# A change to a kernel

A Trainium2 kernel in Tile for eight cores. Each change is traced through the code before it is run; then its result is given, and at the end why.

## The reference

~~~python
import numpy as np
import jax
import jax.numpy as jnp
def _softmax(x, axis=-1):
    return jax.nn.softmax(x, axis=axis)
def _gelu(x):
    return jax.nn.gelu(x, approximate=True)
def _silu(x):
    return jax.nn.silu(x)
def _sigmoid(x):
    return jax.nn.sigmoid(x)
def _layernorm(x, axis=-1, eps=1e-5):
    m = jnp.mean(x, axis=axis, keepdims=True)
    v = jnp.var(x, axis=axis, keepdims=True)
    return (x - m) / jnp.sqrt(v + eps)
def _scatter_add(tgt, idx, src, axis=0):
    return tgt.at[idx].add(src)
def _segment_sum(src, seg, n):
    return jax.ops.segment_sum(src, seg, n)
kernel_name = 'mk_adj_resnorm_d2_adj_256_1b742d'
def setup_float32(seed: int = 0):
    np.random.seed(seed)
    _w = jnp.asarray
    def _rec_inputs():
        import jax
        import jax.numpy as jnp
        _gk = jax.random.key(0)
        x = -0.0005207 + 1.001 * jax.random.normal(jax.random.fold_in(_gk, 1), (8192, 256), jnp.float32)
        _a = jax.random.bernoulli(jax.random.fold_in(_gk, 2), 0.00390625, (8192, 8192))
        _af = _a.astype(jnp.float32)
        _af = _af * jax.random.uniform(jax.random.fold_in(_gk, 3), (8192, 8192), jnp.float32, 0.05, 0.999999)
        adj = _af
        return x, adj
    x, adj = _rec_inputs()
    def _L0_gnn_setup():
        import jax, jax.numpy as jnp
        import numpy as np
        N = 8192
        D = 256
        DENSITY = 0.02
        key = jax.random.key(0)
        k1, k2, k3, k4 = jax.random.split(key, 4)
        inputs = jax.random.normal(k1, (N, D), dtype=jnp.float32)
        vals = jax.random.uniform(k2, (N, N), dtype=jnp.float32, minval=0.1, maxval=1.0)
        mask = jax.random.uniform(k3, (N, N), dtype=jnp.float32) < DENSITY
        adj = jnp.where(mask, vals, 0.0)
        H_v = 0.1 * jax.random.normal(k4, (D, 1), dtype=jnp.float32)
        return {'inputs': inputs, 'adj': adj, 'H_v': H_v}
    _L0_gnn_all = _L0_gnn_setup()
    _L0_gnn_in = {k: v for k, v in _L0_gnn_all.items() if k in ('H_v', )}
    del _L0_gnn_all
    def _L1_gnn_setup():
        import jax, jax.numpy as jnp
        import numpy as np
        N = 8192
        D_IN = 256
        D_OUT = 256
        key = jax.random.key(0)
        k1, k2, k3 = jax.random.split(key, 3)
        x = jax.random.normal(k1, (N, D_IN), dtype=jnp.float32)
        adj = jax.random.uniform(k2, (N, N), dtype=jnp.float32)
        W = jax.random.normal(k3, (D_OUT, D_IN), dtype=jnp.float32) * (1.0 / np.sqrt(D_IN))
        return {'x': x, 'adj': adj, 'W': W}
    _L1_gnn_all = _L1_gnn_setup()
    _L1_gnn_in = {k: v for k, v in _L1_gnn_all.items() if k in ('W', )}
    del _L1_gnn_all
    return {
        "x": x,
        "adj": adj,
        "L0_gnn_H_v": _L0_gnn_in["H_v"],
        "L1_gnn_W": _L1_gnn_in["W"],
    }
def reference_float32(x, adj, L0_gnn_H_v, L1_gnn_W):
    import jax
    import jax.numpy as jnp
    def _L0_gnn_ref(inputs, adj, H_v):
        import jax, jax.numpy as jnp
        import numpy as np
        N = 8192
        D = 256
        DENSITY = 0.02
        scores = jnp.squeeze(inputs @ H_v, -1)
        mask = adj != 0.0
        logits = adj * scores[None, :]
        neg = jnp.asarray(jnp.finfo(logits.dtype).min, logits.dtype)
        logits = jnp.where(mask, logits, neg)
        m = jnp.max(logits, axis=1, keepdims=True)
        e = jnp.where(mask, jnp.exp(logits - m), 0.0)
        s = jnp.sum(e, axis=1, keepdims=True)
        weights = e / jnp.where(s > 0, s, 1.0)
        return weights @ inputs
    def _L1_gnn_ref(x, adj, W):
        import jax, jax.numpy as jnp
        import numpy as np
        N = 8192
        D_IN = 256
        D_OUT = 256
        A_hat = adj + jnp.eye(adj.shape[0], dtype=adj.dtype)
        d_inv_sqrt = jnp.sum(A_hat, axis=1) ** (-0.5)
        A_norm = d_inv_sqrt[:, None] * A_hat * d_inv_sqrt[None, :]
        support = x @ W.T
        out = A_norm @ support
        return jax.nn.relu(out)
    x = _layernorm(x + _L0_gnn_ref(x, adj, L0_gnn_H_v), axis=-1)
    x = _layernorm(x + _L1_gnn_ref(x, adj, L1_gnn_W), axis=-1)
    return x
_drawn_inputs = setup_float32
def setup_float32(seed=0):
    import zlib
    import numpy as np
    out = dict(_drawn_inputs(seed))
    spreads = {}
    factors = {}
    for name, (base, spread) in spreads.items():
        noise = np.random.default_rng([zlib.crc32(name.encode()), seed]).standard_normal(out[name].shape)
        drawn = base * np.exp(spread * noise) if base else spread * noise
        out[name] = jnp.asarray(drawn.astype(out[name].dtype))
    for name, factor in factors.items():
        out[name] = (out[name] * factor).astype(out[name].dtype)
    return out
def setup_inputs():
    return {k: jnp.asarray(v).astype(jnp.bfloat16) for k, v in setup_float32(0).items()}
def reference(**inputs):
    out = reference_float32(**{k: v.astype(jnp.float32) for k, v in inputs.items()})
    return jax.tree.map(lambda v: v.astype(jnp.bfloat16), out)
~~~

## The kernel

This version passes the check below.

~~~python
import contextlib
import concourse.bass as bass
from concourse import mybir
BF = mybir.dt.bfloat16
F32 = mybir.dt.float32
ALU = mybir.AluOpType
ACT = mybir.ActivationFunctionType
GROUPS = [list(range(8))]
ORDER = [(0, r) for r in range(8)] + [(1, r) for r in (5, 6, 7, 0, 1, 2, 3, 4)]
LAG = 4
WARM = {32: 4, 33: 6, 34: 6, 35: 4}
NE = 7
S_MAX = 20.0
SUM_MIN, SUM_MAX = 1e-20, 1e30
O_T = 0
O_OWN = O_T + 16 * 8192
O_Y0 = O_OWN + 4096
O_NAT = O_Y0 + 16512
O_X = O_NAT + 4 * 4096
O_E = O_X + 3 * 4128
O_M = O_E + NE * 2048
O_END = O_M + 3 * 4096
def input_shard_spec():
    return {"adj": (("core_a", "core_b", "hbm"), None)}
def kernel(tc, ins, outs):
    nc = tc.nc
    x, adj, hv, w = ins["x"], ins["adj"], ins["L0_gnn_H_v"], ins["L1_gnn_W"]
    out = outs[0]
    adj_v = adj[:, :].rearrange("(t a h) (r q k) -> h r q a t k", t=16, a=32, h=2, r=8, q=4)
    x_v = x[:, :].rearrange("(r q c b e) d -> r q b c (e d)", r=8, q=4, c=4, b=32, e=2)
    x_first = x[0:1024, :].rearrange("(q c b e) d -> c q b (e d)", q=4, c=4, b=32, e=2)
    out_v = out[:, :].rearrange("(r q c b e) d -> e c q b r d", r=8, q=4, c=4, b=32, e=2)
    with contextlib.ExitStack() as stack:
        stack.enter_context(tc.manual_schedule())
        mem = stack.enter_context(tc.tile_pool(name="mem", bufs=1))
        ps = stack.enter_context(tc.tile_pool(name="ps", bufs=4, space=bass.MemoryType.PSUM))
        at = [O_END]
        def small(shape, dt, name):
            size = 2 if dt == BF else 4
            for n in shape[1:]:
                size *= n
            t = mem.tile(shape, dt, name=name, offset=at[0])
            at[0] += (size + 31) // 32 * 32
            return t
        T = {}
        for n, hr in enumerate(ORDER):
            if n < 15:
                T[hr] = mem.tile([128, 4, 16, 32, 2], BF, name=f"T{n}", offset=O_T + 8192 * n)
        own = mem.tile([128, 4, 2, 256], BF, name="own", offset=O_OWN)
        wt = small([128, 2, 256], BF, "wt")
        ident = small([128, 128], BF, "ident")
        ones = small([128, 1], BF, "ones")
        mhalf = small([128, 4], F32, "mhalf")
        eps = small([128, 1], F32, "eps")
        warm = small([128, 1], F32, "warm")
        s0 = small([128, 8], F32, "s0")
        s0_c = small([128, 8], F32, "s0_c")
        s_c = small([128, 64], F32, "s_c")
        s_loc = small([128, 8], F32, "s_loc")
        s_all = small([128, 8, 8], F32, "s_all")
        hv_t = small([128, 2], BF, "hv_t")
        yl0 = small([128, 4, 258], BF, "yl0")
        dk = [small([128, 2, 4], F32, f"dk{h}") for h in range(2)]
        deg1 = small([128, 4], F32, "deg1")
        okl = small([128, 8], F32, "okl")
        ok_all = small([128, 8, 8], F32, "ok_all")
        okm = small([128, 2], F32, "okm")
        bad = small([128, 1], BF, "bad")
        flag = small([1, 1], mybir.dt.int32, "flag")
        hv_b = mem.tile([128, 256], BF, name="hv_b", offset=O_Y0)
        w_sb = mem.tile([128, 2, 256], BF, name="w_sb", offset=O_Y0 + 512)
        ots = [mem.tile([128, 4, 2, 128], BF, name=f"ot{b}", offset=O_Y0 + 1536 + 2048 * b) for b in range(2)]
        prods = [mem.tile([128, 256], F32, name=f"prod{k}", offset=O_Y0 + 5632 + 1024 * k) for k in range(8)]
        xbuf = [mem.tile([128, 4, 516], BF, name=f"xs{i}", offset=O_X + 4128 * i) for i in range(3)]
        def lhs(t, c, e, v):
            return t[:, c].rearrange("p (v u) a e -> p v e (u a)", v=4)[:, v, e]
        class Post:
            def __init__(self, h, acc, z, xt, yl, tag, extra_deg, rows, dk, n=""):
                self.rows, self.dk = rows, dk
                self.h, self.acc, self.z, self.xt, self.yl, self.tag, self.extra = h, acc, z, xt, yl, tag, extra_deg
                self.mv = small([128, 4, 2], F32, f"mv{h}{n}")
                self.pw = small([128, 2, 4], F32, f"pw{h}{n}")
                self.st = small([128, 4, 8], F32, f"st{h}{n}")
                self.pt, self.py = {}, {}
            def sums(self, v):
                acc, st, pw = self.acc[v], self.st, self.pw
                nc.vector.tensor_scalar(
                    out=st[:, v, 0:1], in0=acc[:, 0:1], scalar1=acc[:, 257:258], scalar2=1e-30, op0=ALU.add, op1=ALU.max
                )
                more = self.extra[:, v : v + 1] if self.extra is not None else 1.0
                nc.vector.tensor_scalar(
                    out=pw[:, v // 2, v % 2 : v % 2 + 1], in0=acc[:, 258:259], scalar1=more, scalar2=None, op0=ALU.add
                )
            def recip(self, p):
                for v in (2 * p, 2 * p + 1):
                    nc.vector.reciprocal(out=self.st[:, v, 1:2], in_=self.st[:, v, 0:1])
            def mix(self, v):
                nc.vector.scalar_tensor_tensor(
                    out=self.z[:, v, :], in0=self.acc[v][:, 1:257], scalar=self.st[:, v, 1:2],
                    in1=self.rows[:, v, self.h, :], op0=ALU.mult, op1=ALU.add,
                )
            def mix_act(self, v):
                nc.scalar.activation(
                    out=self.z[:, v, :], in_=self.acc[v][:, 1:257], func=ACT.Copy, scale=self.st[:, v, 1:2]
                )
            def mix_add(self, v):
                nc.gpsimd.tensor_tensor(
                    out=self.z[:, v, :], in0=self.z[:, v, :], in1=self.rows[:, v, self.h, :], op=ALU.add
                )
            def stats(self, v):
                nc.vector.bn_stats(out=self.st[:, v, 2:8], in_=self.z[:, v, :])
            def aggr(self, p):
                for v in (2 * p, 2 * p + 1):
                    nc.vector.bn_aggr(out=self.mv[:, v, :], in_=self.st[:, v, 2:8])
            def check(self):
                ok, total = okl[:, 4 * self.h : 4 * self.h + 4], self.st[:, :, 0]
                nc.vector.tensor_scalar(out=ok, in0=total, scalar1=SUM_MAX, scalar2=None, op0=ALU.is_le)
                nc.vector.scalar_tensor_tensor(out=ok, in0=total, scalar=SUM_MIN, in1=ok, op0=ALU.is_ge, op1=ALU.mult)
            def power(self, p):
                nc.vector.tensor_scalar(
                    out=self.pw[:, p, 2:4], in0=self.mv[:, 2 * p : 2 * p + 2, 1], scalar1=1e-5, scalar2=None, op0=ALU.add
                )
            def power_root(self, p):
                nc.gpsimd.tensor_tensor(out=self.dk[:, p], in0=self.pw[:, p], in1=mhalf[:], op=ALU.pow)
            def norm_act(self, v):
                st = self.st[:, v]
                nc.vector.scalar_tensor_tensor(
                    out=st[:, 2:3], in0=self.mv[:, v, 0:1], scalar=-1.0, in1=self.dk[:, v // 2, 2 + v % 2 : 3 + v % 2],
                    op0=ALU.mult, op1=ALU.mult,
                )
            def norm_act2(self, v):
                st = self.st[:, v]
                nc.scalar.activation(
                    out=self.rows[:, v, self.h, :], in_=self.z[:, v, :], func=ACT.Identity, bias=st[:, 2:3],
                    scale=self.dk[:, v // 2, 2 + v % 2 : 3 + v % 2],
                )
            def norm(self, v):
                nc.vector.tensor_scalar(
                    out=self.rows[:, v, self.h, :], in0=self.z[:, v, :], scalar1=self.mv[:, v, 0:1],
                    scalar2=self.dk[:, v // 2, 2 + v % 2 : 3 + v % 2], op0=ALU.subtract, op1=ALU.mult,
                )
            def flip(self, p):
                self.pt[p] = ps.tile([128, 2, 2, 128], BF, name=f"pt{self.h}", tag=self.tag)
                for j in range(2):
                    v = 2 * p + j
                    for ic in range(2):
                        nc.tensor.transpose(
                            self.pt[p][:, j, ic, :], self.rows[:, v, self.h, ic * 128 : ic * 128 + 128], ident[:]
                        )
            def copy(self, p, eng):
                src = self.pt[p][:].rearrange("p v i r -> p (v i r)")
                dst = self.xt[:, 2 * p : 2 * p + 2].rearrange("p v d -> p (v d)")
                if eng is nc.scalar:
                    nc.scalar.activation(out=dst, in_=src, func=ACT.Copy)
                else:
                    nc.vector.tensor_copy(out=dst, in_=src)
            def weigh(self, p):
                self.py[p] = ps.tile([128, 2, 256], F32, name=f"py{self.h}", tag=self.tag)
                for j in range(2):
                    for ic in range(2):
                        nc.tensor.matmul(
                            self.py[p][:, j, :], lhsT=self.xt[:, 2 * p + j, ic * 128 : ic * 128 + 128], rhs=wt[:, ic, :],
                            start=(j == 0 and ic == 0), stop=(j == 1 and ic == 1),
                        )
            def scale(self, v, eng):
                src, d = self.py[v // 2][:, v % 2, :], self.dk[:, v // 2, v % 2 : v % 2 + 1]
                if eng is nc.scalar:
                    nc.scalar.activation(out=self.yl[:, v, 0:256], in_=src, func=ACT.Copy, scale=d)
                else:
                    nc.vector.tensor_scalar(out=self.yl[:, v, 0:256], in0=src, scalar1=d, scalar2=None, op0=ALU.mult)
        nats = {}
        def load_nat(m):
            if m >= 32:
                return
            h, r = ORDER[m // 2]
            nat = mem.tile([128, 8, 256], BF, name="nat", tag="nat", bufs=4, offset=O_NAT)
            nats[m] = nat
            for q in range(4):
                nc.sync.dma_start(
                    out=nat[32 * q : 32 * q + 32], in_=adj_v[h, r, q, :, 8 * (m % 2) : 8 * (m % 2) + 8, :]
                )
        def flip_nat(m):
            if m >= 32:
                return
            hr, th = ORDER[m // 2], m % 2
            if hr not in T:
                T[hr] = mem.tile([128, 4, 16, 32, 2], BF, name="T15", offset=O_T + 8192 * 15)
            nc.vector.transpose(
                out=T[hr][:].rearrange("p c (v u) a e -> p c v u (a e)", v=4).bitcast(F32)[:, :, :, 2 * th : 2 * th + 2, :],
                in_=nats.pop(m)[:].bitcast(F32).rearrange("p (u v) (c b) -> p c v u b", u=2, c=4),
            )
        def load_x(n):
            if n in (8, 9, 10) or n >= 16:
                return
            for q in range(4):
                nc.sync.dma_start(out=xbuf[n % 3][32 * q : 32 * q + 32, :, 2:514], in_=x_v[ORDER[n][1], q])
        first_cm = tc.collective(replica_groups=GROUPS, shared_outs=[s_all[:]], sems=1)
        first_cc = first_cm.__enter__()
        nc.sync.dma_start(out=xbuf[0][:, 0, 2:514], in_=x_first[0])
        nc.gpsimd.dma_start(out=hv_b[:], in_=hv[:, :].rearrange("d o -> o d").to_broadcast([128, 256]))
        load_nat(0)
        load_nat(1)
        pid = nc.sync.partition_id()
        x_own_v = x[bass.ds(pid * 1024, 1024), :].rearrange("(q c b e) d -> q b c (e d)", q=4, c=4, b=32, e=2)
        own_f = own[:].rearrange("p c e d -> p c (e d)")
        for q in range(4):
            nc.sync.dma_start(out=own_f[32 * q : 32 * q + 32], in_=x_own_v[q])
        load_nat(2)
        load_nat(3)
        load_x(1)
        nc.vector.memset(ident[:], 1.0)
        nc.gpsimd.affine_select(
            out=ident[:], in_=ident[:], compare_op=ALU.is_equal, fill=0.0, base=0,
            pattern=[[-1, 128]], channel_multiplier=1,
        )
        nc.vector.memset(ones[:], 1.0)
        nc.vector.memset(mhalf[:], -0.5)
        nc.vector.memset(eps[:], 1e-5)
        nc.gpsimd.memset(yl0[:, :, 256:258], 1.0)
        for xb in xbuf:
            nc.gpsimd.memset(xb[:, :, 0:2], 1.0)
            nc.gpsimd.memset(xb[:, :, 514:516], 1.0)
        for c in range(1, 4):
            nc.gpsimd.dma_start(out=xbuf[0][:, c, 2:514], in_=x_first[c])
        nc.gpsimd.dma_start(out=hv_t[:], in_=hv[:, :].rearrange("(i p) o -> p (i o)", p=128))
        nc.scalar.activation(out=warm[:], in_=eps[:], func=ACT.Exp)
        def score0(c):
            for e in range(2):
                nc.vector.scalar_tensor_tensor(
                    out=prods[2 * c + e][:], in0=xbuf[0][:, c, 2 + 256 * e : 258 + 256 * e], scalar=1.0, in1=hv_b[:],
                    op0=ALU.mult, op1=ALU.mult, accum_out=s0[:, 2 * c + e : 2 * c + e + 1],
                )
            nc.vector.tensor_scalar(
                out=s0_c[:, 2 * c : 2 * c + 2], in0=s0[:, 2 * c : 2 * c + 2], scalar1=S_MAX, scalar2=-S_MAX,
                op0=ALU.min, op1=ALU.max,
            )
        def own_flip(half):
            po = ps.tile([128, 4, 2, 128], BF, name="po", tag="B")
            for j in range(4):
                c, e = 2 * half + j // 2, j % 2
                for ic in range(2):
                    nc.tensor.transpose(po[:, j, ic, :], own[:, c, e, ic * 128 : ic * 128 + 128], ident[:])
            return po
        def own_copy(half, po):
            nc.scalar.activation(
                out=ots[half][:].rearrange("p j i r -> p (j i r)"), in_=po[:].rearrange("p j i r -> p (j i r)"),
                func=ACT.Copy,
            )
        def own_score(pso, half):
            for j in range(4):
                for ic in range(2):
                    nc.tensor.matmul(
                        pso[:, 4 * half + j : 4 * half + j + 1], lhsT=ots[half][:, j, ic, :], rhs=hv_t[:, ic : ic + 1],
                        start=(half == 0 and j == 0 and ic == 0), stop=(half == 1 and j == 3 and ic == 1),
                    )
        def w_flip():
            for ic in range(2):
                pt = ps.tile([128, 256], BF, name="ptw", tag="B")
                for oc in range(2):
                    nc.tensor.transpose(pt[:, oc * 128 : oc * 128 + 128], w_sb[:, oc, ic * 128 : ic * 128 + 128], ident[:])
                nc.scalar.activation(out=wt[:, ic, :], in_=pt[:], func=ACT.Copy)
        E, M, accs = {}, {}, {}
        def mask(g, half):
            if g >= 16:
                return
            m_sb = mem.tile([128, 2, 1024], BF, name="m_sb", tag="m", bufs=3, offset=O_M)
            M[g, half] = m_sb
            nc.vector.tensor_scalar(
                out=m_sb[:].rearrange("p c f -> p (c f)"),
                in0=T[ORDER[g]][:, 2 * half : 2 * half + 2].rearrange("p c t a e -> p (c t a e)"),
                scalar1=0.0, scalar2=None, op0=ALU.not_equal,
            )
        def exps(i):
            g, c = i // 4, i % 4
            h, r = ORDER[g]
            e_sb = mem.tile([128, 16, 32, 2], BF, name="e_sb", tag="e", bufs=NE, offset=O_E)
            E[i] = e_sb
            ev = e_sb[:].rearrange("p t a e -> p (t a) e")
            tv = T[h, r][:, c].rearrange("p t a e -> p (t a) e")
            for e in range(2):
                k = 8 * r + 2 * c + e
                sc = s0_c[:, k : k + 1] if g == 0 else s_c[:, k : k + 1]
                nc.scalar.activation(out=ev[:, :, e], in_=tv[:, :, e], func=ACT.Exp, scale=sc)
        def clear(i):
            g, c = i // 4, i % 4
            ef = E[i][:].rearrange("p t a e -> p (t a e)")
            eng = nc.vector if c % 2 == 0 else nc.gpsimd
            eng.tensor_tensor(out=ef, in0=ef, in1=M[g, c // 2][:, c % 2, :], op=ALU.mult)
        def mms(i):
            g, c = i // 4, i % 4
            h, r = ORDER[g]
            if i % 32 == 0:
                accs[h] = [ps.tile([128, 512], F32, name=f"acc{h}{v}", tag="AB"[h]) for v in range(4)]
            accumulate(h, r, c, accs[h], xbuf[g % 3], E[i], i % 32 == 0, i % 32 == 31, h == 0)
        def accumulate(h, r, c, acc, xs, ex, begin, end, all_degs):
            for e in range(2):
                first, fresh, last = begin and e == 0, begin and e == 1, end and e == 1
                for v in range(4):
                    le = ex[:].rearrange("p (v u) a e -> p v e (u a)", v=4)[:, v, e]
                    nc.tensor.matmul(
                        acc[v][:, e : 257 if fresh else e + 257], lhsT=le,
                        rhs=xs[:, c, 1 + 257 * e : 258 + 257 * e - fresh], start=first, stop=False,
                    )
                    if fresh:
                        nc.tensor.matmul(acc[v][:, 257:258], lhsT=le, rhs=ones[:], start=False, stop=False)
                    if all_degs or e == 1:
                        nc.tensor.matmul(
                            acc[v][:, 258:259], lhsT=lhs(T[h, r], c, e, v), rhs=ones[:], start=False, stop=last,
                        )
        def keep_warm(n):
            for k in range(n):
                nc.tensor.matmul(
                    accs[1][k % 4][:, 260:512], lhsT=ident[:], rhs=wt[:, k % 2, 0:252], start=False, stop=False
                )
        box = {}
        pacc = {}
        def part1_h1(lo, hi):
            for idx in range(lo, hi):
                nc_, v = idx // 4, idx % 4
                g, c = 8 + nc_ // 4, nc_ % 4
                if v not in pacc:
                    pacc[v] = ps.tile([128, 512], F32, name=f"pacc{v}", tag="A")
                r = ORDER[g][1]
                nc.tensor.matmul(
                    pacc[v][:, 0:257], lhsT=lhs(T[1, r], c, 0, v), rhs=box["y0"][:, r, c, 0:257],
                    start=nc_ == 0, stop=nc_ == 31,
                )
        bacc = []
        def part1_h0(lo, hi):
            if lo == 0:
                for b in range(2):
                    pb = ps.tile([128, 2, 256], F32, name=f"bacc{b}", tag="A")
                    bacc.append(pb)
                    for j in range(2):
                        nc.tensor.matmul(pb[:, j, :], lhsT=ident[:], rhs=yl0[:, 2 * b + j, 0:256], start=j == 0, stop=False)
            for idx in range(lo, hi):
                rc, v = idx // 4, idx % 4
                r, c = rc // 4, rc % 4
                nc.tensor.matmul(
                    bacc[v // 2][:, v % 2, :], lhsT=lhs(T[0, r], c, 0, v), rhs=box["y0"][:, r, c, 0:256],
                    start=False, stop=(rc == 31 and v % 2 == 1),
                )
        bg = []
        def begin_post0():
            z0 = mem.tile([128, 4, 256], F32, name="z0", offset=O_T + 8192 * 15)
            xt0 = mem.tile([128, 4, 256], BF, name="xt0", offset=O_T + 8192 * 15 + 4096)
            p = box["p0"] = Post(0, accs[0], z0, xt0, yl0, "A", None, own, dk[0])
            bg.extend([
                lambda: p.sums(0),
                lambda: p.sums(1),
                lambda: p.recip(0),
                lambda: p.sums(2),
                lambda: p.sums(3),
                lambda: p.recip(1),
                lambda: p.mix(0),
                lambda: p.mix(1),
                lambda: p.stats(0),
                lambda: p.stats(1),
                lambda: p.aggr(0),
                lambda: p.power(0),
                lambda: p.power_root(0),
                lambda: p.check(),
                lambda: p.norm_act(0),
                lambda: p.norm_act(1),
                lambda: p.stats(2),
                lambda: p.stats(3),
                lambda: p.aggr(1),
                lambda: p.power(1),
                lambda: p.power_root(1),
                lambda: None,
                lambda: None,
                lambda: None,
                lambda: p.norm(2),
                lambda: p.norm(3),
            ])
        def run_bg(n):
            for _ in range(n):
                if bg:
                    bg.pop(0)()
        def open_y0():
            box["y0"] = mem.tile([128, 8, 4, 258], BF, name="y0", offset=O_Y0)
            box["cm"] = tc.collective(replica_groups=GROUPS, shared_outs=[box["y0"][:]], sems=1)
            box["cc"] = box["cm"].__enter__()
        def send_y0():
            cc, y0 = box["cc"], box["y0"]
            inc = cc.remote_dma_broadcast_einops(
                y0[:].rearrange("p r c d -> p r (c d)"), yl0[:].rearrange("p c d -> p (c d)"),
                remote_sem=cc.sems[0], repeat="R p f -> S p R f",
            )
            cc.wait_inc(cc.sems[0], inc, acquire=[y0[:]])
            box["cm"].__exit__(None, None, None)
        P0 = 32 + LAG
        PF = P0 + 7
        PY = PF + 11
        sched = {
            P0: [begin_post0],
            P0 + 3: [lambda: box["p0"].mix_act(2), lambda: box["p0"].mix_act(3)],
            P0 + 4: [lambda: box["p0"].mix_add(2), lambda: box["p0"].mix_add(3)],
            PF: [lambda: box["p0"].norm_act2(0), lambda: box["p0"].norm_act2(1), lambda: box["p0"].flip(0)],
            PF + 1: [open_y0, lambda: box["p0"].flip(1)],
            PF + 2: [lambda: box["p0"].copy(0, nc.scalar)],
            PF + 3: [lambda: box["p0"].copy(1, nc.scalar), lambda: box["p0"].weigh(0)],
            PF + 4: [lambda: box["p0"].weigh(1)],
            PF + 5: [lambda: box["p0"].scale(0, nc.scalar), lambda: box["p0"].scale(1, nc.scalar)],
            PF + 6: [lambda: box["p0"].scale(2, nc.scalar), lambda: box["p0"].scale(3, nc.scalar), send_y0],
        }
        late = {}
        fill = [0]
        def filler(i):
            if i < PY or fill[0] >= 128:
                return
            hi = min(128, 128 * (i - PY + 1) // (64 - PY))
            part1_h1(fill[0], hi)
            fill[0] = hi
        score0(0)
        flip_nat(0)
        score0(1)
        flip_nat(1)
        load_nat(4)
        load_nat(5)
        load_x(2)
        nc.sync.dma_start(out=w_sb[:], in_=w[:, :].rearrange("(oc o) i -> o oc i", o=128))
        mask(0, 0)
        score0(2)
        mm_done = []
        for i in range(64 + LAG):
            g, c = i // 4, i % 4
            for f in sched.get(i, ()):
                f()
            if i < 64:
                exps(i)
            if 0 < i <= 4:
                clear(i - 1)
            if i == 1:
                score0(3)
            if i < 64 and c % 2 == 0 and i > 0:
                m = 2 * (g + 1) + c // 2
                for n in (2, 3) if i == 2 else (m,):
                    flip_nat(n)
                    load_nat(n + 4)
                run_bg(1)
            if 4 < i <= 64:
                clear(i - 1)
                run_bg(1)
            if i < 64:
                if c == 1:
                    mask(g, 1)
                if c == 3:
                    mask(g + 1, 0)
            run_bg(2)
            if i == 1:
                po = [own_flip(0), own_flip(1)]
                for b in range(2):
                    own_copy(b, po[b])
            for u in range(len(mm_done), max(i - LAG, min(i - 2, 1)) + 1):
                mms(u)
                mm_done.append(u)
                if u in WARM:
                    keep_warm(WARM[u])
            if i == 2:
                pso = ps.tile([128, 8], F32, name="pso", tag="B")
                for b in range(2):
                    own_score(pso, b)
                nc.scalar.activation(out=s_loc[:], in_=pso[:], func=ACT.Copy)
                inc = first_cc.remote_dma_broadcast_einops(
                    s_all[:], s_loc[:], remote_sem=first_cc.sems[0], repeat="R p f -> S p R f"
                )
                first_cc.wait_inc(first_cc.sems[0], inc, acquire=[s_all[:]])
                first_cm.__exit__(None, None, None)
            if i == 3:
                nc.vector.tensor_scalar(
                    out=s_c[:], in0=s_all[:].rearrange("p r f -> p (r f)"), scalar1=S_MAX, scalar2=-S_MAX,
                    op0=ALU.min, op1=ALU.max,
                )
            if i == 8:
                w_flip()
            if i == 12:
                nc.vector.tensor_tensor(
                    out=prods[0][:, 0:64], in0=s_all[:].rearrange("p r f -> p (r f)"), in1=s_c[:], op=ALU.is_equal
                )
                nc.vector.tensor_reduce(out=okm[:, 0:1], in_=prods[0][:, 0:64], op=ALU.min, axis=mybir.AxisListType.X)
            if c == 3 and g >= 1:
                load_x(g + 2)
            filler(i)
            for f in late.get(i, ()):
                f()
            if i == 64:
                p1b = mem.tile([128, 4, 256], F32, name="p1b", offset=O_M + 8192)
                for v in range(4):
                    nc.vector.tensor_scalar(
                        out=deg1[:, v : v + 1], in0=pacc[v][:, 256:257], scalar1=1.0, scalar2=None, op0=ALU.add
                    )
                    nc.scalar.activation(out=p1b[:, v, :], in_=pacc[v][:, 0:256], func=ACT.Copy)
        z1 = mem.tile([128, 4, 256], F32, name="z1", offset=O_M)
        y1 = mem.tile([128, 8, 1024], BF, name="y1", offset=O_NAT)
        xt1 = mem.tile([128, 4, 256], BF, name="xt1", offset=O_X + 2 * 4128)
        yl1 = mem.tile([128, 4, 256], BF, name="yl1", offset=O_X + 2 * 4128 + 2048)
        p1a = mem.tile([128, 4, 256], F32, name="p1a", offset=O_M + 4096)
        y1h = y1[:].rearrange("p r (k f) -> p k r f", k=2)
        ylh = yl1[:].rearrange("p (k c) d -> p k (c d)", k=2)
        p = Post(1, accs[1], z1, xt1, yl1, "B", deg1, own, dk[1])
        for k in range(2):
            p.sums(2 * k)
            p.sums(2 * k + 1)
            p.recip(k)
            p.mix(2 * k)
            p.mix(2 * k + 1)
            p.stats(2 * k)
            p.stats(2 * k + 1)
            p.aggr(k)
            p.power(k)
            p.power_root(k)
        for v in range(4):
            p.norm(v)
        p.check()
        with tc.collective(replica_groups=GROUPS, shared_outs=[y1[:], ok_all[:]], sems=3) as cc:
            part1_h0(0, 42)
            for k in range(2):
                lo = (42, 66)[k]
                eng = (nc.scalar, nc.vector)[k]
                p.flip(k)
                part1_h0(lo, lo + 6)
                p.copy(k, eng)
                p.weigh(k)
                part1_h0(lo + 6, lo + 24)
                p.scale(2 * k, nc.scalar)
                p.scale(2 * k + 1, nc.vector)
                inc = cc.remote_dma_broadcast_einops(
                    y1h[:, k], ylh[:, k], remote_sem=cc.sems[k], repeat="R p f -> S p R f"
                )
                cc.wait_inc(cc.sems[k], inc, acquire=[y1h[:, k]])
            inc = cc.remote_dma_broadcast_einops(ok_all[:], okl[:], remote_sem=cc.sems[2], repeat="R p f -> S p R f")
            cc.wait_inc(cc.sems[2], inc, acquire=[ok_all[:]])
            part1_h0(90, 128)
        for v in range(4):
            nc.scalar.activation(
                out=p1b[:, v, :], in_=p1b[:, v, :], func=ACT.Copy, scale=dk[1][:, v // 2, v % 2 : v % 2 + 1]
            )
        for v in range(4):
            nc.scalar.activation(
                out=p1a[:, v, :], in_=bacc[v // 2][:, v % 2, :], func=ACT.Copy,
                scale=dk[0][:, v // 2, v % 2 : v % 2 + 1],
            )
        nc.scalar.activation(out=warm[:], in_=eps[:], func=ACT.Sqrt)
        yv1 = y1[:].rearrange("p r (c d) -> p r c d", c=4)
        o_st = at[0]
        at[0] += 3 * 64
        where = [O_Y0 + 4096 * k for k in range(4)] + [O_E + 4096 * k for k in range(3)] + [O_X + 4128]
        oas = [mem.tile([128, 8, 256], BF, name=f"oa{k}", offset=o) for k, o in enumerate(where)]
        with tc.collective(replica_groups=GROUPS, shared_outs=[o[:] for o in oas], sems=11) as cc:
            for blk in range(8):
                hh, v = blk // 4, blk % 4
                pf = ps.tile([128, 256], F32, name="pf", tag="AB"[blk % 2])
                if hh == 1:
                    nc.tensor.matmul(pf[:], lhsT=ident[:], rhs=yl1[:, v, :], start=True, stop=False)
                for n, (c, r) in enumerate((c, r) for c in range(4) for r in range(8)):
                    nc.tensor.matmul(
                        pf[:], lhsT=lhs(T[hh, r], c, 1, v), rhs=yv1[:, r, c, :], start=(hh == 0 and n == 0), stop=n == 31
                    )
                if blk == 3:
                    nc.vector.tensor_reduce(
                        out=okm[:, 1:2], in_=ok_all[:].rearrange("p r f -> p (r f)"), op=ALU.min, axis=mybir.AxisListType.X
                    )
                    nc.vector.tensor_tensor(out=okm[:, 0:1], in0=okm[:, 0:1], in1=okm[:, 1:2], op=ALU.min)
                    nc.vector.tensor_scalar(out=bad[:], in0=okm[:, 0:1], scalar1=1.0, scalar2=None, op0=ALU.is_lt)
                if blk == 4:
                    total = ps.tile([1, 1], F32, name="total", tag="B")
                    nc.tensor.matmul(total[:], lhsT=bad[:], rhs=ones[:], start=True, stop=True)
                    nc.vector.tensor_copy(out=flag[:], in_=total[:])
                if blk == 7:
                    taken = nc.values_load(flag[0:1, 0:1], min_val=0, max_val=128)
                st = mem.tile([128, 16], F32, name="stf", tag="stf", bufs=3, offset=o_st)
                z = mem.tile([128, 256], F32, name="zf", tag="zf", bufs=2, offset=O_M)
                ob = mem.tile([128, 256], BF, name="ob", tag="ob", bufs=4, offset=O_M + 2048)
                nc.vector.scalar_tensor_tensor(
                    out=z[:], in0=pf[:], scalar=dk[hh][:, v // 2, v % 2 : v % 2 + 1], in1=(p1a, p1b)[hh][:, v, :],
                    op0=ALU.mult, op1=ALU.add,
                )
                nc.vector.scalar_tensor_tensor(
                    out=z[:], in0=z[:], scalar=0.0, in1=own[:, v, hh, :], op0=ALU.max, op1=ALU.add
                )
                nc.vector.bn_stats(out=st[:, 4:10], in_=z[:])
                nc.vector.bn_aggr(out=st[:, 10:12], in_=st[:, 4:10])
                nc.scalar.activation(out=st[:, 3:4], in_=st[:, 11:12], func=ACT.Sqrt, bias=eps[:, 0:1])
                nc.vector.reciprocal(out=st[:, 13:14], in_=st[:, 3:4])
                nc.vector.tensor_scalar(
                    out=ob[:], in0=z[:], scalar1=st[:, 10:11], scalar2=st[:, 13:14], op0=ALU.subtract, op1=ALU.mult
                )
                parts = [slice(0, 128)] if blk < 7 else [slice(32 * q, 32 * q + 32) for q in range(4)]
                for k, part in enumerate(parts):
                    sem = cc.sems[blk + k]
                    inc = cc.remote_dma_broadcast_einops(
                        oas[blk][part], ob[part], remote_sem=sem, repeat="R p f -> S p R f"
                    )
                    cc.wait_inc(sem, inc, acquire=[oas[blk][part]])
                for q in range(4):
                    nc.sync.dma_start(out=out_v[hh, v, q], in_=oas[blk][32 * q : 32 * q + 32])
        with tc.If(taken > 0):
            fo = [O_OWN]
            def ft(shape, dt, name, bufs=1):
                size = 2 if dt == BF else 4
                for n in shape[1:]:
                    size *= n
                size = (size + 31) // 32 * 32
                o = fo[0]
                fo[0] += size * bufs
                assert fo[0] <= O_END
                return [mem.tile(shape, dt, name=f"{name}{k}", offset=o + size * k) for k in range(bufs)]
            (rows,) = ft([128, 4, 2, 256], BF, "f_rows")
            yls = ft([128, 4, 256], BF, "f_yl", 2)
            first_free = fo[0]
            fdk = [small([128, 2, 4], F32, f"f_dk{h}") for h in range(2)]
            fpid = nc.sync.partition_id()
            f_own = x[bass.ds(fpid * 1024, 1024), :].rearrange("(q c b e) d -> q b c (e d)", q=4, c=4, b=32, e=2)
            for q in range(4):
                nc.sync.dma_start(out=rows[32 * q : 32 * q + 32].rearrange("p c e d -> p c (e d)"), in_=f_own[q])
            fx = ft([128, 4, 516], BF, "f_x", 2)
            for xb in fx:
                nc.gpsimd.memset(xb[:, :, 0:2], 1.0)
                nc.gpsimd.memset(xb[:, :, 514:516], 1.0)
            lg = ft([128, 512, 2], F32, "f_lg", 2)
            pen = ft([128, 512, 2], F32, "f_pen", 2)
            (mx,) = ft([128, 512, 2], F32, "f_mx")
            m1, m2 = ft([128, 512], F32, "f_m", 2)
            (mq,) = ft([128, 4, 16], F32, "f_mq")
            (mr,) = ft([128, 16], F32, "f_mr")
            fe = ft([128, 16, 32, 2], BF, "f_e", 2)
            fz, = ft([128, 4, 256], F32, "f_z")
            fxt, = ft([128, 4, 256], BF, "f_xt")
            def logits(h, r, c):
                k = 8 * r + 2 * c
                t = T[h, r][:, c].rearrange("p t a e -> p (t a) e")
                lt, pt = lg[c % 2], pen[c % 2]
                sc = s_all[:].rearrange("p r f -> p (r f)")[:, None, k : k + 2].to_broadcast([128, 512, 2])
                nc.vector.tensor_tensor(out=lt[:], in0=t, in1=sc, op=ALU.mult)
                nc.vector.tensor_scalar(out=pt[:], in0=t, scalar1=0.0, scalar2=-1e30, op0=ALU.is_equal, op1=ALU.mult)
                nc.vector.tensor_tensor(out=lt[:], in0=lt[:], in1=pt[:], op=ALU.add)
                return t, lt
            for h in range(2):
                nc.vector.memset(mx[:], -1e30)
                for r in range(8):
                    for c in range(4):
                        _, lt = logits(h, r, c)
                        nc.vector.tensor_tensor(out=mx[:], in0=mx[:], in1=lt[:], op=ALU.max)
                nc.vector.tensor_tensor(out=m1[:], in0=mx[:, :, 0], in1=mx[:, :, 1], op=ALU.max)
                nc.vector.transpose(out=m2[:], in_=m1[:])
                nc.vector.tensor_reduce(
                    out=mr[:], in_=m2[:].rearrange("p (k b) -> p k b", b=32), op=ALU.max, axis=mybir.AxisListType.X
                )
                for q in range(4):
                    for src in range(4):
                        nc.sync.dma_start(out=mq[32 * q : 32 * q + 32, src, :], in_=mr[32 * src : 32 * src + 32, :])
                nc.vector.tensor_reduce(
                    out=mr[:], in_=mq[:].rearrange("p s k -> p k s"), op=ALU.max, axis=mybir.AxisListType.X
                )
                nc.vector.tensor_copy(
                    out=m2[:].rearrange("p (k b) -> p k b", b=32), in_=mr[:][:, :, None].to_broadcast([128, 16, 32])
                )
                nc.vector.transpose(out=m1[:], in_=m2[:])
                facc = [ps.tile([128, 512], F32, name=f"f_acc{h}{v}", tag="A") for v in range(4)]
                for r in range(8):
                    xs = fx[r % 2]
                    for q in range(4):
                        nc.sync.dma_start(out=xs[32 * q : 32 * q + 32, :, 2:514], in_=x_v[r, q])
                    for c in range(4):
                        t, lt = logits(h, r, c)
                        nc.vector.tensor_tensor(
                            out=lt[:], in0=lt[:], in1=m1[:][:, :, None].to_broadcast([128, 512, 2]), op=ALU.subtract
                        )
                        nc.scalar.activation(out=lt[:], in_=lt[:], func=ACT.Exp)
                        ef = fe[c % 2]
                        nc.vector.scalar_tensor_tensor(
                            out=ef[:].rearrange("p t a e -> p (t a) e"), in0=t, scalar=0.0, in1=lt[:],
                            op0=ALU.not_equal, op1=ALU.mult,
                        )
                        accumulate(h, r, c, facc, xs, ef, r == 0 and c == 0, r == 7 and c == 3, True)
                fp = Post(h, facc, fz, fxt, yls[h], "B", None, rows, fdk[h], "f")
                for k in range(2):
                    fp.sums(2 * k)
                    fp.sums(2 * k + 1)
                    fp.recip(k)
                    for v in (2 * k, 2 * k + 1):
                        fp.mix(v)
                        fp.stats(v)
                    fp.aggr(k)
                    fp.power(k)
                    fp.power_root(k)
                    fp.norm(2 * k)
                    fp.norm(2 * k + 1)
                    fp.flip(k)
                    fp.copy(k, nc.vector)
                    fp.weigh(k)
                    fp.scale(2 * k, nc.vector)
                    fp.scale(2 * k + 1, nc.vector)
            fo[0] = first_free
            fy = ft([128, 8, 1024], BF, "f_y", 2)
            (foa,) = ft([128, 8, 256], BF, "f_oa")
            (fz2,) = ft([128, 256], F32, "f_z2")
            (fob,) = ft([128, 256], BF, "f_ob")
            (fst,) = ft([128, 16], F32, "f_st")
            for e in range(2):
                with tc.collective(replica_groups=GROUPS, shared_outs=[fy[e][:]], sems=1) as cc:
                    inc = cc.remote_dma_broadcast_einops(
                        fy[e][:], yls[e][:].rearrange("p c d -> p (c d)"), remote_sem=cc.sems[0], repeat="R p f -> S p R f"
                    )
                    cc.wait_inc(cc.sems[0], inc, acquire=[fy[e][:]])
            for blk in range(8):
                hh, v = blk // 4, blk % 4
                pf = ps.tile([128, 256], F32, name="f_pf", tag="AB"[blk % 2])
                nc.tensor.matmul(pf[:], lhsT=ident[:], rhs=yls[hh][:, v, :], start=True, stop=False)
                for n in range(64):
                    e, r, c = n % 2, n // 8, n // 2 % 4
                    nc.tensor.matmul(
                        pf[:], lhsT=lhs(T[hh, r], c, e, v), rhs=fy[e][:, r, 256 * c : 256 * c + 256],
                        start=False, stop=n == 63,
                    )
                nc.vector.tensor_scalar(
                    out=fz2[:], in0=pf[:], scalar1=fdk[hh][:, v // 2, v % 2 : v % 2 + 1], scalar2=0.0,
                    op0=ALU.mult, op1=ALU.max,
                )
                nc.vector.tensor_tensor(out=fz2[:], in0=fz2[:], in1=rows[:, v, hh, :], op=ALU.add)
                nc.vector.bn_stats(out=fst[:, 4:10], in_=fz2[:])
                nc.vector.bn_aggr(out=fst[:, 10:12], in_=fst[:, 4:10])
                nc.scalar.activation(out=fst[:, 3:4], in_=fst[:, 11:12], func=ACT.Sqrt, bias=eps[:, 0:1])
                nc.vector.reciprocal(out=fst[:, 13:14], in_=fst[:, 3:4])
                nc.vector.tensor_scalar(
                    out=fob[:], in0=fz2[:], scalar1=fst[:, 10:11], scalar2=fst[:, 13:14], op0=ALU.subtract, op1=ALU.mult
                )
                with tc.collective(replica_groups=GROUPS, shared_outs=[foa[:]], sems=1) as cc:
                    inc = cc.remote_dma_broadcast_einops(foa[:], fob[:], remote_sem=cc.sems[0], repeat="R p f -> S p R f")
                    cc.wait_inc(cc.sems[0], inc, acquire=[foa[:]])
                for q in range(4):
                    nc.sync.dma_start(out=out_v[hh, v, q], in_=foa[32 * q : 32 * q + 32])
~~~

## The check

Each version is built for the chip and then run in the instruction-level simulator with its race detector on. The run must end, and the outputs must be finite and agree with the reference within bounds. A version can fail by a data race, a semaphore race, a deadlock, NaN or inf, wrong values, a read of memory that it has not written, or a refusal by the build. The simulator fills memory that was never written with NaN and refuses most reads of bytes that still belong to an earlier tile. Tile gives a tile its slot at its first write; tiles of one tag take their slots in the order in which the code first writes them, while other ready work may be reordered; a deadlock over slots is found when the kernel is built.

## Change 1, to the kernel above

~~~diff
--- before.py
+++ after.py
@@ -6,10 +6,11 @@
 ALU = mybir.AluOpType
 ACT = mybir.ActivationFunctionType
 GROUPS = [list(range(8))]
-ORDER = [(0, r) for r in range(8)] + [(1, r) for r in (5, 6, 7, 0, 1, 2, 3, 4)]
+ORDER = [(0, r) for r in range(8)] + [(1, r) for r in (5, 6, 7, 4, 0, 1, 2, 3)]
 LAG = 4
 WARM = {32: 4, 33: 6, 34: 6, 35: 4}
 NE = 7
+NK = 2
 S_MAX = 20.0
 SUM_MIN, SUM_MAX = 1e-20, 1e30
 O_T = 0
@@ -27,6 +28,7 @@
     x, adj, hv, w = ins["x"], ins["adj"], ins["L0_gnn_H_v"], ins["L1_gnn_W"]
     out = outs[0]
     adj_v = adj[:, :].rearrange("(t a h) (r q k) -> h r q a t k", t=16, a=32, h=2, r=8, q=4)
+    adj_rows = adj[:, :].rearrange("(u v a h) j -> h v u a j", u=4, v=4, a=32, h=2)
     x_v = x[:, :].rearrange("(r q c b e) d -> r q b c (e d)", r=8, q=4, c=4, b=32, e=2)
     x_first = x[0:1024, :].rearrange("(q c b e) d -> c q b (e d)", q=4, c=4, b=32, e=2)
     out_v = out[:, :].rearrange("(r q c b e) d -> e c q b r d", r=8, q=4, c=4, b=32, e=2)
@@ -61,6 +63,7 @@
         hv_t = small([128, 2], BF, "hv_t")
         yl0 = small([128, 4, 258], BF, "yl0")
         dk = [small([128, 2, 4], F32, f"dk{h}") for h in range(2)]
+        dsum = small([128, 4, NK], F32, "dsum")
         deg1 = small([128, 4], F32, "deg1")
         okl = small([128, 8], F32, "okl")
         ok_all = small([128, 8, 8], F32, "ok_all")
@@ -170,7 +173,17 @@
                     nc.vector.tensor_scalar(out=self.yl[:, v, 0:256], in0=src, scalar1=d, scalar2=None, op0=ALU.mult)
         nats = {}
         def load_nat(m):
+            if m >= 32 + 4 * NK:
+                return
             if m >= 32:
+                piece = mem.tile([128, 1024, 2], BF, name="piece", tag="nat", bufs=4, offset=O_NAT)
+                nats[m] = piece
+                v, k = (m - 32) % 4, (m - 32) // 4
+                for u in range(4):
+                    nc.sync.dma_start(
+                        out=piece[32 * u : 32 * u + 32].rearrange("p f e -> p (f e)"),
+                        in_=adj_rows[1, v, u, :, 2048 * k : 2048 * k + 2048],
+                    )
                 return
             h, r = ORDER[m // 2]
             nat = mem.tile([128, 8, 256], BF, name="nat", tag="nat", bufs=4, offset=O_NAT)
@@ -286,6 +299,12 @@
             ef = E[i][:].rearrange("p t a e -> p (t a e)")
             eng = nc.vector if c % 2 == 0 else nc.gpsimd
             eng.tensor_tensor(out=ef, in0=ef, in1=M[g, c // 2][:, c % 2, :], op=ALU.mult)
+        def degrees(j):
+            piece = nats.pop(32 + j)
+            nc.scalar.activation(
+                out=piece[:, :, 1], in_=piece[:, :, 1], func=ACT.Copy, accum_out=dsum[:, j % 4, j // 4 : j // 4 + 1]
+            )
+            load_nat(36 + j)
         def mms(i):
             g, c = i // 4, i % 4
             h, r = ORDER[g]
@@ -299,11 +318,12 @@
                     le = ex[:].rearrange("p (v u) a e -> p v e (u a)", v=4)[:, v, e]
                     nc.tensor.matmul(
                         acc[v][:, e : 257 if fresh else e + 257], lhsT=le,
-                        rhs=xs[:, c, 1 + 257 * e : 258 + 257 * e - fresh], start=first, stop=False,
+                        rhs=xs[:, c, 1 + 257 * e : 258 + 257 * e - fresh], start=first,
+                        stop=last and not all_degs,
                     )
                     if fresh:
                         nc.tensor.matmul(acc[v][:, 257:258], lhsT=le, rhs=ones[:], start=False, stop=False)
-                    if all_degs or e == 1:
+                    if all_degs or (e == 1 and r >= 2 * NK):
                         nc.tensor.matmul(
                             acc[v][:, 258:259], lhsT=lhs(T[h, r], c, e, v), rhs=ones[:], start=False, stop=last,
                         )
@@ -391,7 +411,7 @@
             box["cm"].__exit__(None, None, None)
         P0 = 32 + LAG
         PF = P0 + 7
-        PY = PF + 11
+        PY = PF + 12
         sched = {
             P0: [begin_post0],
             P0 + 3: [lambda: box["p0"].mix_act(2), lambda: box["p0"].mix_act(3)],
@@ -405,6 +425,8 @@
             PF + 6: [lambda: box["p0"].scale(2, nc.scalar), lambda: box["p0"].scale(3, nc.scalar), send_y0],
         }
         late = {}
+        DEG_AT = {58 + j: [j] for j in range(6)}
+        DEG_AT[64] = [6, 7]
         fill = [0]
         def filler(i):
             if i < PY or fill[0] >= 128:
@@ -482,13 +504,17 @@
             if c == 3 and g >= 1:
                 load_x(g + 2)
             filler(i)
+            for j in DEG_AT.get(i, ()):
+                degrees(j)
             for f in late.get(i, ()):
                 f()
             if i == 64:
                 p1b = mem.tile([128, 4, 256], F32, name="p1b", offset=O_M + 8192)
+                nc.vector.tensor_reduce(out=deg1[:], in_=dsum[:], op=ALU.add, axis=mybir.AxisListType.X)
                 for v in range(4):
                     nc.vector.tensor_scalar(
-                        out=deg1[:, v : v + 1], in0=pacc[v][:, 256:257], scalar1=1.0, scalar2=None, op0=ALU.add
+                        out=deg1[:, v : v + 1], in0=pacc[v][:, 256:257], scalar1=deg1[:, v : v + 1], scalar2=1.0,
+                        op0=ALU.add, op1=ALU.add,
                     )
                     nc.scalar.activation(out=p1b[:, v, :], in_=pacc[v][:, 0:256], func=ACT.Copy)
         z1 = mem.tile([128, 4, 256], F32, name="z1", offset=O_M)
~~~

### Trace

1. The hunks, in order.
   - `ORDER` tail becomes 5,6,7,4,0,1,2,3, and `NK = 2` is new.
   - `adj_rows` is a new row view of `adj`.
   - `dsum` is a new [128,4,2] F32 tile.
   - `load_nat` gains pieces 32..39 in tag `nat` (4 slots).
   - `degrees` is new: ScalarE sum plus `load_nat(36 + j)`.
   - `accumulate` drops some column-258 matmuls and moves `stop`.
   - `PY` moves from 54 to 55.
   - `DEG_AT` schedules `degrees` at i = 58..64.
   - `deg1` is formed from `dsum` and `pacc`.

2. `ORDER` against the x buffers. `load_x` skips n = 8, 9, 10. The earlier n = 5, 6, 7 put r = 5, 6, 7 in buffers 2, 0, 1; n = 8, 9, 10 use buffers 2, 0, 1 with r = 5, 6, 7, so the reuse holds. n = 11 now loads r = 4 into buffer 2 at i = 39, after group 8's matmuls at 32..35. `T15` becomes (1,3), named through `ORDER[15]`; consumers index `T[h, r]`, so nothing depends on the old order.

3. Do the new pieces sum the right elements? Row index in `adj_rows` is ((4u+v)·32+a)·2+h. `flip_nat` puts t = 4u+v at T slot (v,u), and `lhs` gives output row u·32+a for v. The piece's partition is 32u+a with `v = (m - 32) % 4`, so rows agree. Columns 2048k..2048k+2047 for k = 0, 1 cover r = 0..3, and `[:, :, 1]` takes the odd columns (e = 1). The matmuls keep odd columns for `r >= 2 * NK`, that is 4..7. Even columns come from `pacc[v][:, 256:257]`, where `yl0[:, :, 256:258]` is 1. Each column is counted once, and the 1.0 supplies the identity.

4. PSUM flags in `accs[1]`. At i = 32, e = 0 `start` clears the bank's bits; column 258 is first written at r = 5, e = 1 with no start, so it overwrites, and r = 5,6,7,4 accumulate. `keep_warm` touches 260..511 only. At i = 63, r = 3 has no column-258 matmul; `stop=last and not all_degs` is then True on the main matmul. In h = 0 and in the fallback `all_degs` is True, so the column-258 matmul still carries `stop`. The Trainium skill says `last_mm` has no hardware effect, and formerly columns 0..257 ended without a stop of their own, as 258 does now.

5. Space and shape. A piece is 1024·2·2 = 4096 bytes, equal to a nat slot (8·256·2). `O_END` is 207072. Small tiles: 4640 with `dsum`, 384 for two Posts, 192 for `stf`, 64 for `fdk`, 384 for the fallback Posts, giving 5664. The end is 212736, against about 212,800: about 100 bytes spare. It fits.

6. Trace of `load_nat` calls. Loop calls: m = 28 at i = 52 loads 32; 54 loads 33; 56 loads 34; 58 loads 35. At i = 58 `degrees(0)` pops 32 and loads 36; at 59 `degrees(1)` pops 33 and loads 37. At i = 60, g = 15, m = 32: `flip_nat(32)` returns, but `load_nat(n + 4)` is `load_nat(36)`, which the new guard (`m >= 40`) lets through. Likewise i = 62 calls `load_nat(37)`. Pieces 36 and 37 are therefore loaded twice.

7. Is the double load fatal? The first 36 and 37 are overwritten in `nats` and never read. At i = 60 tiles 34, 35, 36 and 37 hold the four slots, and the second 36 needs one. The first 36 has only its four DMAs as accessors, so its release depends on nothing later; from a free pool, its slot is available once they land. If slots rotate instead, the second 36 takes 34's slot, freed by `degrees(2)` on ScalarE later in the same trip. That activation needs only piece 34, already queued on sync earlier, so no cycle results. Then 38 (after `degrees(2)`) under rotation would wait for `degrees(3)`, which needs 35, also queued earlier. 39 and the second 37 take the slots of the unread tiles. No wait reaches back to itself, unless the builder insists on one global order across engines with rotating slots, which the printed lines do not show.

8. Pops. `degrees(4)` at 62 pops the second 36, `degrees(5)` at 63 the second 37, and 6, 7 at 64 pop 38, 39. `load_nat(40..43)` returns. Every key exists and both copies of a piece have the same bytes, so values stand.

9. `degrees` itself: ScalarE Copy on a strided SBUF bf16 view, in place, with an F32 accumulator output. The Trainium skill states that the accumulator adds the fp32 results along the free dimension, so the sum is not low precision. Output and input are the same elements in the same order. All eight `dsum` cells (j % 4, j // 4) are written by i = 64, before the reduce, which comes after the `DEG_AT` loop in that trip.

10. `deg1`: the reduce [128,4,2] → [128,4] on VectorE, then `tensor_scalar` with one PSUM tensor and a [128,1] F32 SBUF scalar, in place. One PSUM input is legal. Tile orders the same-engine dependency. `Post` reads `deg1` in `sums` only after the main loop.

11. `filler` with `PY` = 55: divisor 9; hi is 14 at i = 55 and 128·9//9 = 128 at i = 63. Group 15's blocks start at idx 112, reached at i = 62 (hi = 113); `T15`'s second half is flipped at i = 58. `y0` is sent at 49. `pacc` is complete before the i = 64 read.

12. `y1` occupies `O_NAT`, the four nat slots, and peers write it. Could peers write it while a piece is still being read? `y1` is a later tile at the same offset, opened through `tc.collective(... shared_outs=[y1[:], ...])`; the nat tiles had the same successor, and the pieces' last readers are traced before it. Their releases precede the readiness of `y1`.

13. Weighing: sums, flags, space and slots close. The riskiest access is the second `load_nat(36)` at i = 60, written while four tiles of the tag stand; the line that closes it is `nats[m] = piece` replacing an unread tile whose only accessors are its own loads. A build-time slot deadlock is the remaining risk. The forecast is a pass, with wasted transfers.

Verdict before the run: it passes the check (chance of passing: 84 in 100).

### Result

The version passed the check.

## Why change 1 passed

A near version gave wrong values:

~~~text
AssertionError: relative error 1.710635e-01 > 2e-2
assert 0.17106347482533754 < 0.02
~~~

From that version to this one:

~~~diff
--- before.py
+++ after.py
@@ -7,5 +7,5 @@
 ACT = mybir.ActivationFunctionType
 GROUPS = [list(range(8))]
-ORDER = [(0, r) for r in range(8)] + [(1, r) for r in (4, 5, 6, 7, 0, 1, 2, 3)]
+ORDER = [(0, r) for r in range(8)] + [(1, r) for r in (5, 6, 7, 4, 0, 1, 2, 3)]
 LAG = 4
 WARM = {32: 4, 33: 6, 34: 6, 35: 4}
@@ -412,5 +412,5 @@
         P0 = 32 + LAG
         PF = P0 + 7
-        PY = PF + 11
+        PY = PF + 12
         sched = {
             P0: [begin_post0],
~~~

The reordered `ORDER` could most easily have broken the x rows. `load_x` returns early for `if n in (8, 9, 10)`, so groups 8, 9 and 10 read what groups 5, 6 and 7 left in `xbuf[n % 3]`: r = 5 in buffer 2, r = 6 in buffer 0, r = 7 in buffer 1. Scores and adjacency come from `ORDER[g]`, so the second half must begin with r = 5, 6, 7. `(5, 6, 7, 4, 0, 1, 2, 3)` does; n = 11 is then loaded afresh with r = 4.

The near version began with 4, 5, 6. Its groups 8 to 10 weighted the x rows of blocks 5, 6 and 7 with the exponentials of blocks 4, 5 and 6. Group 11 loaded r = 7 and was right again. Every read found written, finite rows, so only the comparison failed, with `relative error 1.710635e-01 > 2e-2`. This rule comes from the code.

Moving `PY` from 54 to 55 only paces `filler`: either value reaches `hi` = 128 at i = 63 and touches block 15 first at i = 62, after its flip at 58.

The new order also leaves the degree split `r >= 2 * NK` whole. Which columns that split counts depends on the set of r, not on its order, and the near version has the same set.

On a chip. No chip run of this version is shown, and a pass in the simulator leaves that open.

The trace in hindsight. The forecast was right. Step 2 decided it: it paired n = 8, 9, 10 with buffers 2, 0, 1 holding r = 5, 6, 7, which is exactly what the near version broke. The 32..35 in step 2 are arguments of `mms`, not trips: with `LAG = 4` those matmuls are traced in trips 36 to 39, the last of them just before `load_x(11)` in trip 39, so the order it states holds. Recounted and confirmed are the end at 212736, the second loads of pieces 36 and 37 at i = 60 and 62, and `hi` = 14, 113 and 128 at i = 55, 62 and 63. Step 7 left open whether slots rotate, which the printed lines do not show; the pass settles that the build finds no deadlock there. Step 12 rested on release order inferred from Tile, and the simulator reported no race.

To carry over. When an iteration order is permuted, look for skipped loads keyed by position and check, position by position, that the buffer reused still holds the block the new order names.
